# A change to a kernel

A Trainium2 kernel in raw Bass. Each change is traced through the code before it is run; then its result is given, and at the end why.

## The kernel

This version passes the check below.

~~~python
from contextlib import ExitStack
import concourse.bass as bass
from concourse import mybir
F32 = mybir.dt.float32
I32 = mybir.dt.int32
ALU = mybir.AluOpType
ACT = mybir.ActivationFunctionType
AX = mybir.AxisListType
BATCH, FIELDS, DIM = 512, 32, 16
HID = 64
P = 128
TILES = BATCH // P
TCOLS = DIM * P
CH = 512
PC = 2 * CH
KT = FIELDS * HID // P
GR = 4
UNIT = 2
UPJ = KT // UNIT
L0U = 2
DENSE = 16
HOT = ((18, 20, 22, 24), (19, 21, 23, 25), (0, 2), (17, 26), (1,))
HP, HOT_C = 125, 10
HOT_TABLES = [t for group in HOT for t in group]
COLD = [t for t in range(FIELDS) if t not in HOT_TABLES]
def hot_place(t):
    return 2 * DIM * (t % 8 // 2), t // 8, t % 2
assert all(len({hot_place(t)[0] for t in group}) == len(group) for group in HOT)
TOP1, TOP2 = 512, 256
M1, M2 = TOP1 // P, TOP2 // P
X0ROWS = FIELDS + DIM
MADE = 3
ZR = 4
PZR = 2
JOBS = ("L1a", "L0b", "L2a", "L1b", "L0c", "L2b")
POOL_UNITS = {"L1a": 2, "L2a": 2, "L1b": 2, "L2b": 2}
POOL_UNITS_LAST = {"L1a": 3, "L2a": 2, "L1b": 2, "L2b": 2}
POOL_AT = {0: (), 1: (5,), 2: (4, 7), 3: (3, 5, 7)}
GATHERS = {"L1a": 10, "L2a": 5, "L1b": 10, "L2b": 7}
GRANULES = {1: (0, 1, 2, 3), 2: (2, 3, 0, 1)}
def layer(job):
    return int(job[1])
class Counts:
    def __init__(self, last):
        self.last = last
        self.jobs = [j for j in JOBS if not (last and j == "L0c")]
        self.share = POOL_UNITS_LAST if last else POOL_UNITS
        self.dve, self.pool, self.mm, at, pat, mat = {}, {}, {}, 0, 0, 0
        self.dve_ends, self.pool_ends = [], []
        for j in self.jobs:
            self.dve[j], self.pool[j] = at, pat
            self.mm[j] = mat
            if layer(j) == 0:
                self.dve_ends += [mat + n + 1 for n in range(L0U)]
                mat += L0U + 1
            else:
                for pos in range(UPJ):
                    (self.pool_ends if pos in POOL_AT[self.share[j]] else self.dve_ends).append(mat + pos + 1)
                mat += UPJ
            at += L0U if layer(j) == 0 else UPJ - self.share[j]
            pat += self.share.get(j, 0)
        self.dve_units, self.pool_units, self.mm_units = at, pat, mat
    def pool_at(self, job):
        return POOL_AT[self.share[job]]
    def units(self, job):
        n = {True: 0, False: 0}
        for pos in range(UPJ):
            on_pool = pos in self.pool_at(job)
            yield pos, GRANULES[layer(job)][pos // 2], pos % 2, on_pool, n[on_pool]
            n[on_pool] += 1
    def job_number(self, job, i):
        return 6 * i + 2 + self.jobs.index(job)
    def dve_before(self, job, i):
        return L0U + i * BODY.dve_units + self.dve[job]
    def pool_before(self, job, i):
        return i * BODY.pool_units + self.pool[job]
    def used(self, job, i, granule):
        return self.mm_before(job, i) + 2 * GRANULES[layer(job)].index(granule) + 2
    def job_end(self, job, i):
        n = L0U if layer(job) == 0 else UPJ - self.share[job]
        return self.dve_before(job, i) + n, self.pool_before(job, i) + self.share.get(job, 0)
    def mm_before(self, job, i):
        return L0U + 1 + i * BODY.mm_units + self.mm[job]
    def mm_end(self, job, i):
        return self.mm_before(job, i) + (L0U + 1 if layer(job) == 0 else UPJ)
    def mm_when_free(self, job, n, on_pool, i):
        mine, before, ring = (self.pool_ends, BODY.pool_ends, PZR) if on_pool else (self.dve_ends, BODY.dve_ends, ZR)
        u = (self.pool if on_pool else self.dve)[job] + n - ring
        off = mine[u] if u >= 0 else max(before[u] - BODY.mm_units, -L0U)
        return L0U + 1 + i * BODY.mm_units + off
BODY, LAST = Counts(False), Counts(True)
assert BODY.dve_units % ZR == 0 and BODY.pool_units % PZR == 0
assert sum(GATHERS.values()) == FIELDS
def pair_of(job, i):
    return 2 * i + "abc".index(job[2])
def program(nc, dense_ctx, ids, tables, w_top1, b_top1, w_top2, b_top2, w_top3, w0, w1, w2, out):
    ctx = ExitStack()
    with ctx:
        def sb(name, shape, dt=F32):
            return ctx.enter_context(nc.sbuf_tensor(name, shape, dt))
        def sem(name):
            return ctx.enter_context(nc.semaphore(name))
        x0_dram = nc.dram_tensor("x0_dram", (TILES, X0ROWS, TCOLS), F32)
        w0_h2 = nc.dram_tensor("w0_h2", (FIELDS, 2 * FIELDS, HID), F32)
        w0_m2 = nc.dram_tensor("w0_m2", (X0ROWS, FIELDS, HID), F32)
        idx = sb("idx", [P, FIELDS], I32)
        idx1 = sb("idx1", [P, FIELDS], I32)
        emb = sb("emb", [P, FIELDS * DIM])
        dctx = sb("dctx", [P, DENSE])
        ident = sb("ident", [P, P])
        x0t = sb("x0t", [P, 4, P])
        rep = sb("rep", [P, PC])
        shf = sb("shf", [P, 4, PC])
        bc = sb("bc", [P, 6, GR, PC])
        z = sb("z", [P, ZR, UNIT, PC])
        pz = sb("pz", [P, PZR, UNIT, PC])
        z16 = sb("z16", [P, PC])
        xdup = sb("xdup", [P, 2, PC])
        xs = sb("xs", [P, 2, CH])
        zp = sb("zp", [P, 3, 2, P])
        zin = sb("zin", [P, 3, P])
        dense_t = sb("dense_t", [DENSE, P])
        h1 = sb("h1", [P, M1, P])
        h2 = sb("h2", [P, M2, P])
        yrow = sb("yrow", [1, P])
        w0s = sb("w0s", [P, 4, HID])
        w16s = sb("w16s", [P, HID])
        w0a = pz[:, 1, 0, 0:4 * HID].rearrange("p (t k) -> p t k", k=HID)
        w0b = pz[:, 1, 0, 4 * HID:8 * HID].rearrange("p (t k) -> p t k", k=HID)
        w16a = pz[0:DIM, 1, 0, 8 * HID:9 * HID]
        w16b = pz[0:DIM, 1, 0, 9 * HID:10 * HID]
        bc_flat = bc.rearrange("p s t c -> p (s t c)")
        used = 0
        def borrow(words):
            nonlocal used
            used += words
            assert used <= 6 * GR * PC
            return bc_flat[0:HP, used - words:used]
        ids_bc = borrow(P * FIELDS).bitcast(I32).rearrange("p (b t) -> p b t", t=FIELDS)
        row_no = borrow(2 * HOT_C).bitcast(I32).rearrange("p (k c) -> p k c", k=2)
        hot_c = {t: tables[t].shape[0] // HP for t in HOT_TABLES}
        assert all(tables[t].shape[0] == HP * c and c <= HOT_C for t, c in hot_c.items())
        hot_sizes = sorted(set(hot_c.values()))
        assert len(hot_sizes) <= 2
        hot_rows = {t: borrow(c * DIM).rearrange("p (c d) -> p c d", d=DIM) for t, c in hot_c.items()}
        odd_words = sum(c for t, c in hot_c.items() if t % 2) * 2 * DIM
        hot_odd = borrow(odd_words).rearrange("p (c d) -> p c d", d=2 * DIM)
        odd_at = {}
        for t in HOT_TABLES:
            if t % 2:
                odd_at[t] = sum(hot_c[u] for u in odd_at)
        onehot = {t: borrow(c * P).rearrange("p (c b) -> p c b", b=P) for t, c in hot_c.items()}
        x0r = borrow(PC)[0:FIELDS, :]
        pick = borrow(GR * P)[0:FIELDS, :]
        wl = sb("wl", [P, 2, KT, HID])
        wt1 = sb("wt1", [P, 3, TOP1])
        wt1d = sb("wt1d", [DENSE, TOP1])
        wt2 = sb("wt2", [P, M1, TOP2])
        wt3 = sb("wt3", [P, M2])
        bt1 = sb("bt1", [P, M1])
        bt2 = sb("bt2", [P, M2])
        y_ps = ctx.enter_context(nc.psum_tensor("y_ps", [P, 2, CH], F32))
        x_ps = ctx.enter_context(nc.psum_tensor("x_ps", [P, 2, PC], F32))
        t_ps = ctx.enter_context(nc.psum_tensor("t_ps", [P, 4, P], F32))
        m_ps = ctx.enter_context(nc.psum_tensor("m_ps", [P, 4, P], F32))
        hot_ps = [m_ps[:, :, :], y_ps[:, 1, :].rearrange("p (q b) -> p q b", b=P)]
        ids_loaded = sem("ids_loaded")
        ids1_loaded = sem("ids1_loaded")
        dctx_loaded = sem("dctx_loaded")
        ids_spread = sem("ids_spread")
        hot_loaded = [sem(f"hot_loaded{n}") for n in range(len(HOT))]
        hot_zeroed = sem("hot_zeroed")
        numbered = sem("numbered")
        onehot_made = sem("onehot_made")
        hot_mm = sem("hot_mm")
        hot_shifted = sem("hot_shifted")
        hot_summed = sem("hot_summed")
        gathered = sem("gathered")
        x0_transposed = sem("x0_transposed")
        x0t_ready = sem("x0t_ready")
        x0_stored = sem("x0_stored")
        l0_loaded = [sem(f"l0_loaded{n}") for n in range(L0U)]
        l0_first = [sem(f"l0_first{t}") for t in range(4)]
        x0r_loaded = sem("x0r_loaded")
        pick_ready = sem("pick_ready")
        repeated = sem("repeated")
        first_made = sem("first_made")
        bc_loaded = [sem(f"bc_loaded{n}") for n in range(6)]
        z_made = sem("z_made")
        z16_made = sem("z16_made")
        pz_made = sem("pz_made")
        x_ready = sem("x_ready")
        xdup_ready = sem("xdup_ready")
        xs_ready = sem("xs_ready")
        dsum_done = sem("dsum_done")
        zin_ready = sem("zin_ready")
        h1_mm = sem("h1_mm")
        h1_ready = sem("h1_ready")
        h2_mm = sem("h2_mm")
        h2_ready = sem("h2_ready")
        y_mm = sem("y_mm")
        contracted = sem("contracted")
        y_copied = sem("y_copied")
        y_stored = sem("y_stored")
        dense_transposed = sem("dense_transposed")
        dense_ready = sem("dense_ready")
        zeroed = sem("zeroed")
        ident_ready = sem("ident_ready")
        w0_copied = sem("w0_copied")
        w0_loaded = sem("w0_loaded")
        w0_summed = sem("w0_summed")
        w_loaded = sem("w_loaded")
        wt_loaded = sem("wt_loaded")
        def bc_slot(pair_parity, granule):
            return granule + (4 * pair_parity if granule < 2 else 0)
        def bc_count(job, i, granule):
            second = "abc".index(job[2])
            return 32 * (i + 1) if granule < 2 else 32 * (2 * i + second + 1)
        def parity(job):
            return "abc".index(job[2]) % 2
        made_inc = 32 // (2 * GR)
        zero_list = [zp[:], zin[:], z16[:], w16s[:]]
        block = ctx.enter_context(nc.Block())
        @block.sync
        def _(sp):
            def load_l0(base, loaded=[l0_loaded[t // UNIT] for t in range(4)]):
                sp.dma_start(rep[:, :], bass.AP(x0_dram, base, [[0, 4], [TCOLS, FIELDS], [1, PC]])).then_inc(loaded[0], 16)
                for t in range(4):
                    if t == UNIT:
                        sp.dma_start(z16[0:DIM, :], bass.AP(x0_dram, base + DIM * TCOLS, [[TCOLS, DIM], [1, PC]])).then_inc(loaded[t], 16)
                    sp.dma_start(shf[:, t, :], bass.AP(x0_dram, base + 4 * t * TCOLS,
                                                       [[TCOLS, 4], [TCOLS, FIELDS], [1, PC]])).then_inc(loaded[t], 16)
            def load_bc(base, half, granule):
                slot = bc_slot(half, granule)
                for j in range(2):
                    sp.dma_start(bc[HID * j:HID * (j + 1), slot, :, :],
                                 bass.AP(x0_dram, base + j * TCOLS if j else base, [[0, HID], [2 * TCOLS, GR], [1, PC]])).then_inc(bc_loaded[slot], 16)
            def start(tile, half, granule=0):
                return tile * (X0ROWS * TCOLS) + (half * PC + 2 * GR * granule * TCOLS)
            sp.dma_start(idx[:, :], ids[0:P, :]).then_inc(ids_loaded, 16)
            sp.dma_start(ids_bc, bass.AP(ids.tensor, 0, [[0, HP], [FIELDS, P], [1, FIELDS]])).then_inc(ids_spread, 16)
            for n, group in enumerate(HOT):
                for t in group:
                    sp.dma_start(hot_rows[t], tables[t].rearrange("(p c) d -> p c d", p=HP)).then_inc(hot_loaded[n], 16)
            sp.dma_start(idx1[:, :], ids[P:2 * P, :]).then_inc(ids1_loaded, 16)
            sp.dma_start(w0_h2[:, 0:FIELDS, :], w0).then_inc(w0_copied, 16)
            sp.dma_start(w0_h2[:, FIELDS:2 * FIELDS, :], w0).then_inc(w0_copied, 16)
            sp.dma_start(w0_m2[0:FIELDS, :, :], w0).then_inc(w0_copied, 16)
            sp.dma_start(w0_m2[FIELDS:X0ROWS, :, :], w0[0:DIM, :, :]).then_inc(w0_copied, 16)
            for n, w in enumerate((w1, w2)):
                for j in range(2):
                    sp.dma_start(wl[HID * j:HID * (j + 1), n, :, :],
                                 w.rearrange("(t j) h k -> j h t k", j=2)[j]).then_inc(w_loaded, 16)
            sp.wait_ge(w0_copied, 4 * 16)
            for j in range(4):
                rows = slice(FIELDS * j, FIELDS * (j + 1))
                sp.dma_start(w0a[rows, :, :], bass.AP(w0_h2, j * HID, [[(2 * FIELDS + 1) * HID, FIELDS], [4 * HID, 4], [1, HID]])).then_inc(w0_loaded, 16)
                sp.dma_start(w0b[rows, :, :], bass.AP(w0_m2, j * FIELDS * HID, [[(FIELDS + 1) * HID, FIELDS], [4 * FIELDS * HID, 4], [1, HID]])).then_inc(w0_loaded, 16)
            sp.dma_start(w16a, bass.AP(w0_h2, DIM * HID, [[(2 * FIELDS + 1) * HID, DIM], [1, HID]])).then_inc(w0_loaded, 16)
            sp.dma_start(w16b, bass.AP(w0_m2, DIM * FIELDS * HID, [[(FIELDS + 1) * HID, DIM], [1, HID]])).then_inc(w0_loaded, 16)
            for c in range(2):
                sp.dma_start(wt1[HID * c:HID * (c + 1), :, :], w_top1[0:3 * HID, :].rearrange("(l k) n -> k l n", l=3)).then_inc(wt_loaded, 16)
            sp.dma_start(wt1d[:, :], w_top1[3 * HID:3 * HID + DENSE, :]).then_inc(wt_loaded, 16)
            sp.dma_start(wt2[:, :, :], w_top2.rearrange("(t p) n -> p t n", p=P)).then_inc(wt_loaded, 16)
            with nc.allow_non_contiguous_dma(reason="a few hundred words, once"):
                sp.dma_start(wt3[:, :], w_top3.rearrange("(t p) o -> p (t o)", p=P)).then_inc(wt_loaded, 16)
                sp.dma_start(bt1[:, :], b_top1.rearrange("(t p) -> p t", p=P)).then_inc(wt_loaded, 16)
                sp.dma_start(bt2[:, :], b_top2.rearrange("(t p) -> p t", p=P)).then_inc(wt_loaded, 16)
            sp.wait_ge(x0_stored, 2 * 16)
            sp.wait_ge(zeroed, 1 + len(zero_list))
            sp.dma_start(x0r, bass.AP(x0_dram, 0, [[TCOLS, FIELDS], [1, PC]])).then_inc(x0r_loaded, 16)
            load_l0(start(0, 0), l0_first)
            for g in range(4):
                if g != MADE:
                    load_bc(start(0, 0, g), 0, g)
            def body(i, c):
                if not c.last:
                    sp.wait_ge(gathered, 16 * (len(COLD) + FIELDS * (i + 1)))
                    sp.dma_start(idx[:, :], ids[bass.ds((i + 2) % TILES * P, P), :]).then_inc(ids_loaded, 16)
                sp.wait_ge(contracted, c.mm_before("L1a", i))
                sp.dma_start(dctx[:, :], dense_ctx[bass.ds(i * P, P), :]).then_inc(dctx_loaded, 16)
                load_l0(start(i, 1))
                load_bc(start(i, 1, 0), 1, 0)
                load_bc(start(i, 1, 1), 1, 1)
                for g in (2, 3):
                    sp.wait_ge(contracted, c.used("L2a", i, g))
                    load_bc(start(i, 1, g), 1, g)
                if c.last:
                    return
                sp.wait_ge(x0_stored, 2 * 16 * (i + 2))
                load_l0(start(i + 1, 0))
                sp.wait_ge(contracted, c.mm_end("L2a", i))
                load_bc(start(i + 1, 0, 0), 0, 0)
                load_bc(start(i + 1, 0, 1), 0, 1)
                for g in (2, 3):
                    sp.wait_ge(contracted, c.used("L2b", i, g))
                    load_bc(start(i + 1, 0, g), 0, g)
            with sp.Fori(0, TILES - 1) as i:
                body(i, BODY)
            body(TILES - 1, LAST)
            sp.wait_ge(y_stored, 16 * (TILES + 1))
        @block.gpsimd
        def _(pool):
            pool.memset(ident[:, :], 0.0).then_inc(zeroed, 1)
            for t in zero_list:
                pool.memset(t, 0.0).then_inc(zeroed, 1)
            pool.memset(xs[:, 1, :], 0.0).then_inc(xs_ready, 1)
            pool.memset(dense_t[:, :], 0.0).then_inc(dense_ready, 1)
            pool.wait_ge(zeroed, 1)
            pool.affine_select(out=ident[:, :], in_=ident[:, :], compare_op=ALU.not_equal, fill=1.0,
                               base=0, pattern=[[-1, P]], channel_multiplier=1).then_inc(ident_ready, 1)
            for k, c in enumerate(hot_sizes):
                pool.iota(row_no[:, k, 0:c], pattern=[[1, c]], base=0, channel_multiplier=c).then_inc(numbered, 1)
            def gather(ts, idx=idx):
                for t in ts:
                    pool.indirect_dma_start(out=emb[:, DIM * t:DIM * (t + 1)], out_offset=None, in_=tables[t],
                                            in_offset=bass.IndirectOffsetOnAxis(ap=idx[:, t:t + 1], axis=0)).then_inc(gathered, 16)
            pool.wait_ge(hot_zeroed, 1)
            pool.wait_ge(ids_loaded, 16)
            gather(COLD)
            pool.wait_ge(ids1_loaded, 16)
            pool.wait_ge(x0_transposed, 1)
            gather(range(FIELDS), idx1)
            def body(i, c):
                got = 0
                for job in ("L1a", "L2a", "L1b", "L2b"):
                    src = layer(job) - 1
                    if c.share[job]:
                        pool.wait_ge(xdup_ready, 2 * pair_of(job, i) + src + 1)
                    for _, g, half, on_pool, n in c.units(job):
                        if not on_pool:
                            continue
                        slot = (c.pool[job] + n) % PZR
                        bslot = bc_slot(parity(job), g)
                        if job == "L1a" and n == 1 and not c.last:
                            pool.wait_ge(ids_loaded, 16 * (i + 2))
                            pool.wait_ge(x0_transposed, i + 2)
                        pool.wait_ge(bc_loaded[bslot], bc_count(job, i, g))
                        pool.wait_ge(contracted, c.mm_when_free(job, n, True, i))
                        pool.tensor_tensor(out=pz[:, slot, :, :],
                                           in0=xdup[:, src, None, :].broadcast_to([P, UNIT, PC]),
                                           in1=bc[:, bslot, UNIT * half:UNIT * (half + 1), :], op=ALU.mult).then_inc(pz_made, 1)
                    if not c.last:
                        with pool.If(i < TILES - 2):
                            gather(range(got, got + GATHERS[job]))
                        got += GATHERS[job]
            with pool.Fori(0, TILES - 1) as i:
                body(i, BODY)
            body(TILES - 1, LAST)
        @block.vector
        def _(dve):
            def l0_units(p, slot0, free):
                for n in range(L0U):
                    dve.wait_ge(l0_loaded[n], 3 * 16 * p)
                    dve.wait_ge(contracted, free[n])
                    dve.tensor_tensor(out=z[:, (slot0 + n) % ZR, :, :], in0=rep[:, None, :].broadcast_to([P, UNIT, PC]),
                                      in1=shf[:, UNIT * n:UNIT * (n + 1), :], op=ALU.mult).then_inc(z_made, 1)
                dve.tensor_tensor(out=z16[0:DIM, :], in0=rep[0:DIM, :], in1=z16[0:DIM, :], op=ALU.mult).then_inc(z16_made, 1)
            def dsum(number, par, lay, pr):
                dve.wait_ge(xs_ready, number + 1)
                dve.tensor_reduce(out=zp[:, lay, pr, :], in_=xs[:, par, :].rearrange("p (d b) -> p b d", b=P),
                                  op=ALU.add, axis=AX.X).then_inc(dsum_done, 1)
            def zadd(lay, number, mlps):
                dve.wait_ge(dsum_done, number + 1)
                if mlps is not None:
                    dve.wait_ge(h1_mm, mlps)
                dve.tensor_tensor(out=zin[:, lay, :], in0=zp[:, lay, 0, :], in1=zp[:, lay, 1, :], op=ALU.add).then_inc(zin_ready, 1)
            for area in (emb[:, :], hot_odd, hot_ps[0], hot_ps[1]):
                dve.memset(area, 0.0).then_inc(hot_zeroed, 1)
            dve.wait_ge(numbered, len(hot_sizes))
            dve.wait_ge(ids_spread, 16)
            for t in HOT_TABLES:
                k, c = hot_sizes.index(hot_c[t]), hot_c[t]
                dve.tensor_tensor(out=onehot[t], in0=ids_bc[:, None, :, t].broadcast_to([HP, c, P]),
                                  in1=row_no[:, k, 0:c, None].broadcast_to([HP, c, P]), op=ALU.is_equal).then_inc(onehot_made, 1)
            dve.wait_ge(zeroed, 1 + len(zero_list))
            dve.wait_ge(w0_loaded, 10 * 16)
            dve.tensor_copy(w0s[0:FIELDS, 0, :], w0a[0:FIELDS, 0, :]).then_inc(w0_summed, 1)
            dve.tensor_tensor(out=w0s[0:FIELDS, 1:4, :], in0=w0a[0:FIELDS, 1:4, :], in1=w0b[0:FIELDS, 1:4, :], op=ALU.add).then_inc(w0_summed, 1)
            for j in range(1, 4):
                rows = slice(FIELDS * j, FIELDS * (j + 1))
                dve.tensor_tensor(out=w0s[rows, :, :], in0=w0a[rows, :, :], in1=w0b[rows, :, :], op=ALU.add).then_inc(w0_summed, 1)
            dve.tensor_tensor(out=w16s[0:DIM, :], in0=w16a, in1=w16b, op=ALU.add).then_inc(w0_summed, 1)
            dve.wait_ge(ident_ready, 1)
            dve.tensor_copy(pick.rearrange("m (r n) -> m r n", n=HID),
                            ident[0:FIELDS, 2 * GR * MADE:2 * GR * (MADE + 1), None].broadcast_to([FIELDS, 2 * GR, HID])).then_inc(pick_ready, 1)
            dve.wait_ge(hot_mm, len(HOT))
            dve.tensor_copy(x0t[:, :, :], hot_ps[0]).then_inc(hot_summed, 1)
            dve.wait_ge(hot_summed, 1)
            dve.tensor_tensor(out=x0t[:, :, :], in0=x0t[:, :, :], in1=hot_ps[1], op=ALU.add).then_inc(hot_summed, 1)
            dve.wait_ge(hot_summed, 2)
            dve.wait_ge(x0_transposed, 1)
            dve.tensor_tensor(out=x0t[:, :, :], in0=x0t[:, :, :], in1=t_ps[:, :, :], op=ALU.add).then_inc(x0t_ready, 1)
            for t in range(4):
                dve.wait_ge(l0_first[t], 16 * (2 if t in (0, UNIT) else 1))
                if t == UNIT:
                    dve.tensor_tensor(out=z16[0:DIM, :], in0=rep[0:DIM, :], in1=z16[0:DIM, :], op=ALU.mult).then_inc(z16_made, 1)
                dve.tensor_tensor(out=z[:, t // UNIT, t % UNIT, :], in0=rep[:, :], in1=shf[:, t, :],
                                  op=ALU.mult).then_inc(z_made if t % UNIT else first_made, 1)
            dsum(1, 0, 0, 0)
            def body(i, c):
                def units(job, hooks):
                    if layer(job) == 0:
                        l0_units(pair_of(job, i), L0U + c.dve[job], [c.mm_when_free(job, n, False, i) for n in range(L0U)])
                        return
                    src = layer(job) - 1
                    dve.wait_ge(x_ready, 2 * pair_of(job, i) + src + 1)
                    for _, g, half, on_pool, n in c.units(job):
                        if on_pool:
                            continue
                        if n in hooks:
                            hooks[n]()
                        bslot = bc_slot(parity(job), g)
                        dve.wait_ge(bc_loaded[bslot], bc_count(job, i, g))
                        dve.wait_ge(contracted, c.mm_when_free(job, n, False, i))
                        dve.tensor_tensor(out=z[:, (L0U + c.dve[job] + n) % ZR, :, :],
                                          in0=x_ps[:, src, None, :].broadcast_to([P, UNIT, PC]),
                                          in1=bc[:, bslot, UNIT * half:UNIT * (half + 1), :], op=ALU.mult).then_inc(z_made, 1)
                def sums(job, lay, pr, mlps=None):
                    def run():
                        number = c.job_number(job, i)
                        dsum(number, c.jobs.index(job) % 2, lay, pr)
                        if mlps is not None:
                            zadd(lay, number, mlps)
                    return run
                def sums_before():
                    dsum(6 * i + 1, 1, 2, 1)
                    zadd(2, 6 * i + 1, None)
                units("L1a", {3: sums_before})
                units("L0b", {})
                units("L2a", {2: sums("L1a", 1, 0), 5: sums("L0b", 0, 1, i + 1)})
                units("L1b", {3: sums("L2a", 2, 0)})
                if not c.last:
                    units("L0c", {})
                    units("L2b", {2: sums("L1b", 1, 1, i + 1), 5: sums("L0c", 0, 0)})
                else:
                    units("L2b", {3: sums("L1b", 1, 1, i + 1)})
                    sums("L2b", 2, 1, i + 1)()
            with dve.Fori(0, TILES - 1) as i:
                body(i, BODY)
            body(TILES - 1, LAST)
        @block.scalar
        def _(act):
            def spread(bank, src):
                for dst, done in ((x_ps, x_ready), (xdup, xdup_ready)):
                    for c in range(2):
                        for half in range(2):
                            op = act.activation(dst[HID * half:HID * (half + 1), src, CH * c:CH * (c + 1)],
                                                y_ps[HID * c:HID * (c + 1), bank, :], ACT.Relu)
                    op.then_inc(done, 1)
            def keep(bank, par):
                act.activation(xs[:, par, :], y_ps[:, bank, :], ACT.Relu).then_inc(xs_ready, 1)
            def copy_x0(tile):
                act.wait_ge(x0_transposed, tile + 1)
                act.activation(x0t[:, :, :], t_ps[:, :, :], ACT.Copy).then_inc(x0t_ready, 1)
            def store_x0(tile):
                act.wait_ge(x0t_ready, tile + 1)
                for row, quarters in ((0, 4), (FIELDS, 2)):
                    dst = bass.AP(x0_dram, tile * (X0ROWS * TCOLS) + row * TCOLS, [[P, P], [8 * TCOLS, quarters], [1, P]])
                    act.dma_start(dst, x0t[:, 0:quarters, :]).then_inc(x0_stored, 16)
            def evac(i, c, job):
                number = c.job_number(job, i)
                par = c.jobs.index(job) % 2
                act.wait_ge(contracted, c.mm_end(job, i))
                if layer(job) < 2:
                    spread(par, layer(job))
                act.wait_ge(dsum_done, number - 1)
                keep(par, par)
            def top1(n):
                act.wait_ge(h1_mm, n + 1)
                for m in range(M1):
                    op = act.activation(h1[:, m, :], m_ps[:, m, :], ACT.Relu, bias=bt1[:, m:m + 1])
                op.then_inc(h1_ready, 1)
            def top2(n):
                act.wait_ge(h2_mm, n + 1)
                for m in range(M2):
                    op = act.activation(h2[:, m, :], m_ps[:, m, :], ACT.Relu, bias=bt2[:, m:m + 1])
                op.then_inc(h2_ready, 1)
            def top3(n, block_row):
                act.wait_ge(y_mm, n + 1)
                act.activation(yrow[:, :], m_ps[0:1, 0, :], ACT.Copy).then_inc(y_copied, 1)
                act.wait_ge(y_copied, n + 1)
                act.dma_start(out[bass.ds(block_row * P, P), :].rearrange("b o -> o b"), yrow[:, :]).then_inc(y_stored, 16)
            act.wait_ge(hot_zeroed, 2)
            for n, group in enumerate(HOT):
                act.wait_ge(hot_loaded[n], 16 * len(group))
                for t in group:
                    if t % 2:
                        act.activation(hot_odd[:, odd_at[t]:odd_at[t] + hot_c[t], DIM:2 * DIM], hot_rows[t], ACT.Copy).then_inc(hot_shifted, 1)
            store_x0(0)
            act.wait_ge(zeroed, 1 + len(zero_list))
            act.wait_ge(wt_loaded, 7 * 16)
            for h in range(2 * GR):
                act.wait_ge(repeated, h + 1)
                act.activation(bc[:, bc_slot(0, MADE), h // 2, CH * (h % 2):CH * (h % 2 + 1)], x_ps[:, 1, CH * (h % 2):CH * (h % 2 + 1)],
                               ACT.Copy).then_inc(bc_loaded[bc_slot(0, MADE)], made_inc)
            act.wait_ge(contracted, L0U + 1)
            keep(0, 0)
            spread(0, 0)
            def body(i, c):
                if not c.last:
                    act.wait_ge(x0_stored, 2 * 16 * (i + 1))
                    copy_x0(i + 1)
                    store_x0(i + 1)
                evac(i, c, "L1a")
                top1(i)
                evac(i, c, "L0b")
                top2(i)
                evac(i, c, "L2a")
                top3(i, (i + TILES - 1) % TILES)
                act.wait_ge(dense_transposed, i + 1)
                act.wait_ge(h1_mm, i + 1)
                act.activation(dense_t[:, :], m_ps[0:DENSE, 1, :], ACT.Copy).then_inc(dense_ready, 1)
                evac(i, c, "L1b")
                if not c.last:
                    evac(i, c, "L0c")
                evac(i, c, "L2b")
                act.wait_ge(y_stored, 16 * (i + 1))
            with act.Fori(0, TILES - 1) as i:
                body(i, BODY)
            body(TILES - 1, LAST)
            top1(TILES)
            top2(TILES)
            top3(TILES, TILES - 1)
        @block.tensor
        def _(pe):
            def tile_mms(bank, weights, products, start, stop):
                for c in range(2):
                    op = pe.matmul(y_ps[HID * c:HID * (c + 1), bank, :], weights, products[:, CH * c:CH * (c + 1)],
                                   start=start, stop=stop)
                return op
            def l0_job(first, p, slot0, bank):
                for n in range(L0U):
                    pe.wait_ge(z_made, first + n + 1)
                    for t in range(UNIT):
                        op = tile_mms(bank, w0s[:, UNIT * n + t, :], z[:, (slot0 + n) % ZR, t, :], n == 0 and t == 0, False)
                    op.then_inc(contracted, 1)
                pe.wait_ge(z16_made, p + 1)
                tile_mms(bank, w16s[:, :], z16[:, :], False, True).then_inc(contracted, 1)
            def transposes(tile):
                pe.wait_ge(gathered, 16 * (len(COLD) + FIELDS * tile))
                pe.wait_ge(x0t_ready, tile)
                for q in range(4):
                    op = pe.transpose(t_ps[:, q, :], emb[:, P * q:P * (q + 1)], ident[:, :])
                op.then_inc(x0_transposed, 1)
            pe.wait_ge(hot_zeroed, 4)
            done = odd = 0
            for n, group in enumerate(HOT):
                done += len(group)
                odd += sum(t % 2 for t in group)
                pe.wait_ge(hot_loaded[n], 16 * len(group))
                if odd:
                    pe.wait_ge(hot_shifted, odd)
                pe.wait_ge(onehot_made, done)
                for c in range(HOT_C):
                    for t in group:
                        if c < hot_c[t]:
                            row, q, upper = hot_place(t)
                            rows = hot_odd[:, odd_at[t] + c, :] if upper else hot_rows[t][:, c, :]
                            width = 2 * DIM if upper else DIM
                            op = pe.matmul(hot_ps[upper][row:row + width, q, :], rows, onehot[t][:, c, :], start=c == 0, stop=c == hot_c[t] - 1)
                op.then_inc(hot_mm, 1)
            pe.wait_ge(ident_ready, 1)
            pe.wait_ge(zeroed, 1 + len(zero_list))
            transposes(0)
            pe.wait_ge(w0_summed, 6)
            pe.wait_ge(w_loaded, 4 * 16)
            pe.wait_ge(pick_ready, 1)
            pe.wait_ge(x0r_loaded, 16)
            for h in range(2 * GR):
                if h >= 2:
                    pe.wait_ge(bc_loaded[bc_slot(0, MADE)], (h - 1) * made_inc)
                cols = slice(CH * (h % 2), CH * (h % 2 + 1))
                pe.matmul(x_ps[:, 1, cols], pick[:, P * (h // 2):P * (h // 2 + 1)], x0r[:, cols], start=True, stop=True).then_inc(repeated, 1)
            for t in range(4):
                pe.wait_ge(z_made if t % UNIT else first_made, t // UNIT + 1)
                if t == UNIT:
                    pe.wait_ge(z16_made, 1)
                    tile_mms(0, w16s[:, :], z16[:, :], False, False).then_inc(contracted, 1)
                op = tile_mms(0, w0s[:, t, :], z[:, t // UNIT, t % UNIT, :], t == 0, t == 3)
                if t % UNIT:
                    op.then_inc(contracted, 1)
            pe.wait_ge(wt_loaded, 7 * 16)
            pe.wait_ge(xdup_ready, 1)
            def mlp1_begin(n):
                pe.wait_ge(zin_ready, 3 * n)
                pe.wait_ge(dense_ready, n + 1)
                for m in range(M1):
                    cols = slice(P * m, P * (m + 1))
                    pe.matmul(m_ps[:, m, :], wt1d[:, cols], dense_t[:, :], start=m == 0, stop=False, skip_group_check=True)
                    for lay in range(2):
                        pe.matmul(m_ps[:, m, :], wt1[:, lay, cols], zin[:, lay, :], start=False, stop=False, skip_group_check=True)
            def mlp1_end(n):
                pe.wait_ge(zin_ready, 3 * n + 1)
                for m in range(M1):
                    op = pe.matmul(m_ps[:, m, :], wt1[:, 2, P * m:P * (m + 1)], zin[:, 2, :], start=False, stop=True, skip_group_check=True)
                op.then_inc(h1_mm, 1)
            def mlp1(n):
                pe.wait_ge(zin_ready, 3 * n + 1)
                pe.wait_ge(dense_ready, n + 1)
                for m in range(M1):
                    cols = slice(P * m, P * (m + 1))
                    for lay in range(3):
                        pe.matmul(m_ps[:, m, :], wt1[:, lay, cols], zin[:, lay, :], start=lay == 0, stop=False)
                    op = pe.matmul(m_ps[:, m, :], wt1d[:, cols], dense_t[:, :], start=False, stop=True)
                op.then_inc(h1_mm, 1)
            def mlp2(n):
                pe.wait_ge(h1_ready, n + 1)
                for m in range(M2):
                    for t in range(M1):
                        op = pe.matmul(m_ps[:, m, :], wt2[:, t, P * m:P * (m + 1)], h1[:, t, :], start=t == 0, stop=t == M1 - 1)
                op.then_inc(h2_mm, 1)
            def mlp3(n):
                pe.wait_ge(h2_ready, n + 1)
                for t in range(M2):
                    op = pe.matmul(m_ps[0:1, 0, :], wt3[:, t:t + 1], h2[:, t, :], start=t == 0, stop=t == M2 - 1)
                op.then_inc(y_mm, 1)
            def dense(i):
                pe.wait_ge(dctx_loaded, 16 * (i + 1))
                pe.wait_ge(y_copied, i + 1)
                pe.transpose(m_ps[0:DENSE, 1, :], dctx[:, :], ident[:, :]).then_inc(dense_transposed, 1)
            def body(i, c):
                def job(name, middle=None, at=4):
                    number = c.job_number(name, i)
                    bank = c.jobs.index(name) % 2
                    pe.wait_ge(xs_ready, number - 1)
                    if layer(name) == 0:
                        l0_job(c.dve_before(name, i), pair_of(name, i), L0U + c.dve[name], bank)
                        return
                    for pos, g, half, on_pool, n in c.units(name):
                        if pos == at and middle:
                            middle()
                        if on_pool:
                            pe.wait_ge(pz_made, c.pool_before(name, i) + n + 1)
                            src = pz[:, (c.pool[name] + n) % PZR, :, :]
                        else:
                            pe.wait_ge(z_made, c.dve_before(name, i) + n + 1)
                            src = z[:, (L0U + c.dve[name] + n) % ZR, :, :]
                        for t in range(UNIT):
                            op = tile_mms(bank, wl[:, layer(name) - 1, GR * g + UNIT * half + t, :], src[:, t, :],
                                          pos == 0 and t == 0, pos == UPJ - 1 and t == UNIT - 1)
                        op.then_inc(contracted, 1)
                job("L1a", middle=None if c.last else lambda: transposes(i + 1))
                mlp1(i)
                job("L0b")
                mlp2(i)
                job("L2a")
                mlp3(i)
                job("L1b", middle=lambda: dense(i))
                if not c.last:
                    job("L0c")
                job("L2b", middle=(lambda: mlp1_begin(TILES)) if c.last else None, at=UPJ - 1)
            with pe.Fori(0, TILES - 1) as i:
                body(i, BODY)
            body(TILES - 1, LAST)
            mlp1_end(TILES)
            mlp2(TILES)
            mlp3(TILES)
def kernel(**inputs):
    import numpy as np
    import concourse.bacc as bacc
    from concourse.bass_utils import run_bass_kernel_spmd
    nc = bacc.Bacc("TRN2", target_bir_lowering=False, num_devices=1, dynamic_dma_scratch_size=8192)
    arrays, args = {}, {}
    for name, value in inputs.items():
        a = np.ascontiguousarray(value)
        arrays[f"in_{name}"] = a
        args[name] = nc.dram_tensor(f"in_{name}", a.shape, mybir.dt.from_np(a.dtype), kind="ExternalInput").ap()
    out = nc.dram_tensor("out_0", (BATCH, 1), F32, kind="ExternalOutput").ap()
    program(nc, args["dense_ctx"], args["ids"], [args[f"tbl_{t}"] for t in range(FIELDS)],
            args["W_top1"], args["b_top1"], args["W_top2"], args["b_top2"], args["W_top3"],
            args["L0_rec_W0"], args["L0_rec_W1"], args["L0_rec_W2"], out)
    return run_bass_kernel_spmd(nc, [arrays], core_ids=[0]).results[0]["out_0"]
~~~

## The check

Each version is built for the chip and then run in the instruction-level simulator with its race detector on. The run must end, and the outputs must be finite and agree with the reference within bounds. A version can fail by a data race, a semaphore race, a deadlock, NaN or inf, wrong values, a read of memory that it has not written, or a refusal by the build. The simulator fills memory that was never written with NaN and refuses most reads of bytes that still belong to an earlier tile.

## Change 1, to the kernel above

~~~diff
--- before.py
+++ after.py
@@ -150,8 +150,9 @@
             if t % 2:
                 odd_at[t] = sum(hot_c[u] for u in odd_at)
         onehot = {t: borrow(c * P).rearrange("p (c b) -> p c b", b=P) for t, c in hot_c.items()}
-        x0r = borrow(PC)[0:FIELDS, :]
-        pick = borrow(GR * P)[0:FIELDS, :]
+        used += GR * P
+        assert used <= 6 * GR * PC
+        pick = bc_flat[:, used - GR * P:used]
         wl = sb("wl", [P, 2, KT, HID])
         wt1 = sb("wt1", [P, 3, TOP1])
         wt1d = sb("wt1d", [DENSE, TOP1])
@@ -181,7 +182,7 @@
         x0_stored = sem("x0_stored")
         l0_loaded = [sem(f"l0_loaded{n}") for n in range(L0U)]
         l0_first = [sem(f"l0_first{t}") for t in range(4)]
-        x0r_loaded = sem("x0r_loaded")
+        rep_loaded = sem("rep_loaded")
         pick_ready = sem("pick_ready")
         repeated = sem("repeated")
         first_made = sem("first_made")
@@ -223,8 +224,8 @@
         block = ctx.enter_context(nc.Block())
         @block.sync
         def _(sp):
-            def load_l0(base, loaded=[l0_loaded[t // UNIT] for t in range(4)]):
-                sp.dma_start(rep[:, :], bass.AP(x0_dram, base, [[0, 4], [TCOLS, FIELDS], [1, PC]])).then_inc(loaded[0], 16)
+            def load_l0(base, loaded=[l0_loaded[t // UNIT] for t in range(4)], rep_loaded=l0_loaded[0]):
+                sp.dma_start(rep[:, :], bass.AP(x0_dram, base, [[0, 4], [TCOLS, FIELDS], [1, PC]])).then_inc(rep_loaded, 16)
                 for t in range(4):
                     if t == UNIT:
                         sp.dma_start(z16[0:DIM, :], bass.AP(x0_dram, base + DIM * TCOLS, [[TCOLS, DIM], [1, PC]])).then_inc(loaded[t], 16)
@@ -268,8 +269,7 @@
                 sp.dma_start(bt2[:, :], b_top2.rearrange("(t p) -> p t", p=P)).then_inc(wt_loaded, 16)
             sp.wait_ge(x0_stored, 2 * 16)
             sp.wait_ge(zeroed, 1 + len(zero_list))
-            sp.dma_start(x0r, bass.AP(x0_dram, 0, [[TCOLS, FIELDS], [1, PC]])).then_inc(x0r_loaded, 16)
-            load_l0(start(0, 0), l0_first)
+            load_l0(start(0, 0), l0_first, rep_loaded)
             for g in range(4):
                 if g != MADE:
                     load_bc(start(0, 0, g), 0, g)
@@ -382,7 +382,9 @@
                 dve.tensor_tensor(out=w0s[rows, :, :], in0=w0a[rows, :, :], in1=w0b[rows, :, :], op=ALU.add).then_inc(w0_summed, 1)
             dve.tensor_tensor(out=w16s[0:DIM, :], in0=w16a, in1=w16b, op=ALU.add).then_inc(w0_summed, 1)
             dve.wait_ge(ident_ready, 1)
-            dve.tensor_copy(pick.rearrange("m (r n) -> m r n", n=HID),
+            dve.memset(pick, 0.0).then_inc(pick_ready, 1)
+            dve.wait_ge(pick_ready, 1)
+            dve.tensor_copy(pick[0:FIELDS, :].rearrange("m (r n) -> m r n", n=HID),
                             ident[0:FIELDS, 2 * GR * MADE:2 * GR * (MADE + 1), None].broadcast_to([FIELDS, 2 * GR, HID])).then_inc(pick_ready, 1)
             dve.wait_ge(hot_mm, len(HOT))
             dve.tensor_copy(x0t[:, :, :], hot_ps[0]).then_inc(hot_summed, 1)
@@ -391,8 +393,9 @@
             dve.wait_ge(hot_summed, 2)
             dve.wait_ge(x0_transposed, 1)
             dve.tensor_tensor(out=x0t[:, :, :], in0=x0t[:, :, :], in1=t_ps[:, :, :], op=ALU.add).then_inc(x0t_ready, 1)
+            dve.wait_ge(rep_loaded, 16)
             for t in range(4):
-                dve.wait_ge(l0_first[t], 16 * (2 if t in (0, UNIT) else 1))
+                dve.wait_ge(l0_first[t], 16 * (2 if t == UNIT else 1))
                 if t == UNIT:
                     dve.tensor_tensor(out=z16[0:DIM, :], in0=rep[0:DIM, :], in1=z16[0:DIM, :], op=ALU.mult).then_inc(z16_made, 1)
                 dve.tensor_tensor(out=z[:, t // UNIT, t % UNIT, :], in0=rep[:, :], in1=shf[:, t, :],
@@ -490,13 +493,17 @@
             store_x0(0)
             act.wait_ge(zeroed, 1 + len(zero_list))
             act.wait_ge(wt_loaded, 7 * 16)
-            for h in range(2 * GR):
+            def keep_repeat(h):
                 act.wait_ge(repeated, h + 1)
-                act.activation(bc[:, bc_slot(0, MADE), h // 2, CH * (h % 2):CH * (h % 2 + 1)], x_ps[:, 1, CH * (h % 2):CH * (h % 2 + 1)],
-                               ACT.Copy).then_inc(bc_loaded[bc_slot(0, MADE)], made_inc)
+                cols = slice(CH * (h % 2), CH * (h % 2 + 1))
+                act.activation(bc[:, bc_slot(0, MADE), h // 2, cols], x_ps[:, 1, cols], ACT.Copy).then_inc(bc_loaded[bc_slot(0, MADE)], made_inc)
+            for h in range(6):
+                keep_repeat(h)
             act.wait_ge(contracted, L0U + 1)
             keep(0, 0)
             spread(0, 0)
+            for h in (6, 7):
+                keep_repeat(h)
             def body(i, c):
                 if not c.last:
                     act.wait_ge(x0_stored, 2 * 16 * (i + 1))
@@ -529,6 +536,9 @@
                     op = pe.matmul(y_ps[HID * c:HID * (c + 1), bank, :], weights, products[:, CH * c:CH * (c + 1)],
                                    start=start, stop=stop)
                 return op
+            def keep_warm(n):
+                for _ in range(n):
+                    pe.matmul(x_ps[:, 0, 0:CH], ident[:, :], zp[:, 0:2, :, :], start=True, stop=True)
             def l0_job(first, p, slot0, bank):
                 for n in range(L0U):
                     pe.wait_ge(z_made, first + n + 1)
@@ -543,6 +553,8 @@
                 for q in range(4):
                     op = pe.transpose(t_ps[:, q, :], emb[:, P * q:P * (q + 1)], ident[:, :])
                 op.then_inc(x0_transposed, 1)
+            pe.wait_ge(ident_ready, 1)
+            pe.wait_ge(zeroed, 1 + len(zero_list))
             pe.wait_ge(hot_zeroed, 4)
             done = odd = 0
             for n, group in enumerate(HOT):
@@ -560,26 +572,35 @@
                             width = 2 * DIM if upper else DIM
                             op = pe.matmul(hot_ps[upper][row:row + width, q, :], rows, onehot[t][:, c, :], start=c == 0, stop=c == hot_c[t] - 1)
                 op.then_inc(hot_mm, 1)
-            pe.wait_ge(ident_ready, 1)
-            pe.wait_ge(zeroed, 1 + len(zero_list))
             transposes(0)
+            keep_warm(9)
             pe.wait_ge(w0_summed, 6)
             pe.wait_ge(w_loaded, 4 * 16)
-            pe.wait_ge(pick_ready, 1)
-            pe.wait_ge(x0r_loaded, 16)
-            for h in range(2 * GR):
+            def repeat(h):
                 if h >= 2:
                     pe.wait_ge(bc_loaded[bc_slot(0, MADE)], (h - 1) * made_inc)
                 cols = slice(CH * (h % 2), CH * (h % 2 + 1))
-                pe.matmul(x_ps[:, 1, cols], pick[:, P * (h // 2):P * (h // 2 + 1)], x0r[:, cols], start=True, stop=True).then_inc(repeated, 1)
-            for t in range(4):
+                pe.matmul(x_ps[:, 1, cols], pick[:, P * (h // 2):P * (h // 2 + 1)], rep[:, cols], start=True, stop=True).then_inc(repeated, 1)
+            def l0_first_tile(t):
                 pe.wait_ge(z_made if t % UNIT else first_made, t // UNIT + 1)
-                if t == UNIT:
-                    pe.wait_ge(z16_made, 1)
-                    tile_mms(0, w16s[:, :], z16[:, :], False, False).then_inc(contracted, 1)
                 op = tile_mms(0, w0s[:, t, :], z[:, t // UNIT, t % UNIT, :], t == 0, t == 3)
                 if t % UNIT:
                     op.then_inc(contracted, 1)
+            pe.wait_ge(pick_ready, 2)
+            pe.wait_ge(rep_loaded, 16)
+            for h in range(3):
+                repeat(h)
+            l0_first_tile(0)
+            repeat(3)
+            repeat(4)
+            l0_first_tile(1)
+            repeat(5)
+            pe.wait_ge(z16_made, 1)
+            tile_mms(0, w16s[:, :], z16[:, :], False, False).then_inc(contracted, 1)
+            l0_first_tile(2)
+            l0_first_tile(3)
+            repeat(6)
+            repeat(7)
             pe.wait_ge(wt_loaded, 7 * 16)
             pe.wait_ge(xdup_ready, 1)
             def mlp1_begin(n):
~~~

### Trace

1. The diff, hunk by hunk.
- `x0r` goes. `pick` becomes `bc_flat[:, used - GR * P:used]`, 512 words on all 128 partitions.
- Semaphore `x0r_loaded` becomes `rep_loaded`.
- `load_l0` gains a parameter for the semaphore of the `rep` DMA, by default `l0_loaded[0]`.
- The `x0r` DMA goes. The first `load_l0` passes `rep_loaded`.
- Vector: memset of `pick`, a wait, then the copy into rows 0..31, so `pick_ready` reaches 2.
- Vector: a wait on `rep_loaded`; the count for `l0_first[0]` falls to 16.
- Scalar: copies 0..5 into bc slot 3, then `keep` and `spread`, then copies 6 and 7.
- Tensor: new `keep_warm` writing `x_ps[:, 0, 0:CH]` from `ident` and `zp`.
- Tensor: the ident and zeroed waits move ahead of the hot matmuls.
- Tensor: nine warm matmuls; `repeat(h)` reads `rep` in place of `x0r`; repeats are interleaved with the first layer-0 tiles, and 6 and 7 come after tile 3.

2. Space and shape of `pick`. The borrowed total drops by 1024 words, since `x0r` is gone, so the assert on `used` is weaker than before. Stationary `pick[:, P*(h//2):...]` is 128x128 and moving `rep[:, cols]` is 128x512, which is one fp32 bank of output. Contraction now runs over 128 partitions. Rows 32..127 of `pick` are zero by the memset, and rows 32..127 of `rep` come from the DMA pattern `[[0, 4], [TCOLS, FIELDS], [1, PC]]`, which fills 4*32 = 128 partitions with finite copies. The product is therefore the same selection as before. PE waits `pick_ready` 2 (memset plus copy) and `rep_loaded` 16 before the first read. Closed.

3. Vector order on `pick`: memset increments to 1, `dve.wait_ge(pick_ready, 1)`, then the copy increments to 2. The overlapping write is separated by a completion wait. The memset touches words past `onehot`, which no hot matmul reads. Closed.

4. Counts of the load semaphores. First tile: `rep` gives `rep_loaded` 16; `shf` 0 gives `l0_first[0]` 16; `l0_first[2]` gets `z16` and `shf` 2, 32; the others 16. Vector waits 16, 32 for `t == UNIT`, 16, and `rep_loaded` 16. Later tiles: `l0_loaded[0]` receives `rep`, `shf` 0 and `shf` 1 = 48; `l0_loaded[1]` receives `z16`, `shf` 2 and `shf` 3 = 48. These match `3 * 16 * p`.

5. Can Tensor and Scalar deadlock? `made_inc` is 32/8 = 4. `repeat(2)` needs 4 on `bc_loaded[3]`, `repeat(3)` 8, `repeat(4)` 12, `repeat(5)` 16, `repeat(6)` 20, `repeat(7)` 24. Copies 0..5 supply 4..24, each needing only `repeated` h+1. Then Scalar waits `contracted` 3, which comes from tile 1, the `z16` pair and tile 3, all ahead of `repeat(6)`. `repeat(6)` and `repeat(7)` need only copies 4 and 5. Copies 6 and 7 follow `spread`. No cycle. The final value is 32, which L1a's granule 3 waits for.

6. The moved waits `ident_ready` 1 and `zeroed` 5: Pool issues the memsets and the affine_select before its `hot_zeroed` wait, with no wait on Tensor. No cycle.

7. `keep_warm`: it reads `zp[:, 0:2, :, :]`, 2*2*128 = 512 columns, zeroed under the `zeroed` wait, and writes one 2 KiB bank. The first Vector write to `zp` is `dsum(1, 0, 0, 0)`, after `xs_ready` 2, which comes from `keep(0, 0)` after `contracted` 3. Tensor matmuls complete in program order, as the Trainium skill's TensorE page says, so the nine are complete by then. Scalar's `spread(0, 0)` into `x_ps[:, 0]` is behind the same wait.

8. PSUM while Scalar and Tensor overlap: `repeat(6)` and `repeat(7)` write the two banks of `x_ps[:, 1]`. Scalar meanwhile reads `y_ps[:, 0]` and writes the banks of `x_ps[:, 0]`. Before `repeat(6)` rewrites the first bank, copy 4 is awaited (20); before `repeat(7)`, copy 5 (24). L1a's Vector products read `x_ps[:, 0]` first. Layer 1's `spread` into `x_ps[:, 1]` is later on Scalar, behind copies 6 and 7. The bank clears of the repeats do not touch the open group in `y_ps[:, 0]`. Closed.

9. `rep` used to be read by Vector only. Now Tensor reads it up to `repeat(7)`. Who next writes `rep`, and behind what? In the sync body at i = 0: `sp.wait_ge(gathered, 16 * (len(COLD) + FIELDS * (i + 1)))`, the `idx` DMA, `sp.wait_ge(contracted, c.mm_before("L1a", i))`, the `dctx` DMA, then `load_l0(start(i, 1))`, whose first instruction is the DMA into `rep[:, :]`. `mm_before("L1a", 0)` is `L0U + 1 + 0 + 0` = 3.

10. Does `contracted` 3 cover the repeats? Increments: `l0_first_tile(1)` makes 1, the `z16` pair 2, `l0_first_tile(3)` 3. In the Tensor stream, `repeat(6)` and `repeat(7)` follow `l0_first_tile(3)`. Value 3 thus says that tiles 0..3 and repeats 0..5 are done and says nothing of 6 and 7. Those two increment only `repeated`, which Scalar alone waits on.

11. Is there another path from `repeat(7)` to that DMA? The `gathered` wait needs 19 + 32 gathers. Pool issues them after `ids1_loaded` and `x0_transposed` 1, from the `transposes(0)` that precedes the repeats. The earlier sync waits are `x0_stored` and `zeroed`. None depends on `repeated`, on `bc_loaded[3]` or on a later `contracted`. Nothing orders the DMA write of `rep` with the reads `rep[:, cols]` in `repeat(6)` and `repeat(7)`. `repeat(6)` reads columns 0..511, `repeat(7)` 512..1023, on all 128 partitions, and the DMA writes all of it with the second half of the columns (`half * PC`). If the DMA lands first, the last quarter of bc slot 3 is made from the wrong columns.

12. Does `pick` have the same exposure? The sync queue goes on to load slots 4 and 5 behind the same value 3. `pick` lies just past the `onehot` areas, in a slot that depends on the table sizes, which are not printed. If it lies in slot 4 or 5, that load also races with the two repeats. The finding of step 11 does not need this.

13. Weighing: shapes, counts, PSUM banks and the interleaved waits hold. The fault is the unordered pair on `rep`: Tensor reads in `repeat(6)` and `repeat(7)` against the DMA released at `contracted` 3. The missing order exists on every schedule, though the accesses may fall apart in time because of the `gathered` wait. Wrong values would be the consequence if the bytes changed in time; a detector that goes by ordering reports the race first. The forecast is a data race on `rep`.

Verdict before the run: it fails with a data race (chance of passing: 8 in 100).

### Result

The version failed with a data race.

~~~text
RaceCondition: Single-core race (core 0)
WRITE(rep) without proper synchronization with prior op READ(rep) which is PE instruction #144, but this WRITE is only synchronized with PE instructions through #143. The current op is SDMA packets on HWDGE queue of SP (qSPDynamicHW) engines 0,1,2,3 (#55 on engine 0).
Prior Instruction I-1485 :  PE Matmult wait:S[bc_loaded3]>=20 out=[dt.float32@x_ps_set+1024:[[2048, 128], [1, 512]]] in=[dt.float32@rep_set:[[1024, 128], [1, 512]], dt.float32@bc_set+22516:[[24576, 128], [1, 128]]] start_tensor_calc=True stop_tensor_calc=True tile_size=(128, 128) tile_position=(0, 0)  update:S[repeated]++1
Current Instruction I-151 :  SP DMACopy out=[dt.float32@rep_set:[[1024, 128], [1, 1], [1, 1024]], R64[SP_bcreg0_lo:SP_bcreg0_hi]] in=[dt.float32@x0_dram_set:R[SP_tmp_149][[0, 4], [2048, 32], [1, 1024]], R64[SP_bcreg0_lo:SP_bcreg0_hi]] queue=qSPDynamicHW mode=Copy oob_is_err=True cce_op=AluOpType.bypass single_packet=False ant_dge_precooked=False  update:S[l0_loaded0]+=16
~~~

## Trying a fix

Steps 9-11 found it: PE #144, waiting `bc_loaded3` at 20, is `repeat(6)`; the `rep` DMA is ordered only through #143. By 22516, `pick` spans words 22132..22643, in slot 5, realising step 12. One `repeated` wait at 8 on sync covers both.

~~~diff
--- before.py
+++ after.py
@@ -296,4 +296,5 @@
                     sp.wait_ge(contracted, c.used("L2b", i, g))
                     load_bc(start(i + 1, 0, g), 0, g)
+            sp.wait_ge(repeated, 2 * GR)
             with sp.Fori(0, TILES - 1) as i:
                 body(i, BODY)
~~~

`repeated` reaches exactly 8 when `repeat(7)` completes, so every body DMA, including those into `rep` and slot 5, follows all eight reads. The new risk is a deadlock: the repeats need Scalar copies 0..5, weights and first-tile loads, all issued by sync before this wait, and no DMA from the body. No later increment disturbs the count. A further fault hidden behind the first seems unlikely, since the remaining waits and PSUM banks hold. Chance of passing: 91 in 100.

The patched version passed the check.

The run confirms that order behind `repeated` 8 clears the report. It does not test slot 5 alone, and the patched version was not run on a chip. The wait cures the fault: all eight repeats have finished reading `rep` and `pick` before either is overwritten. Of what the try lists, Scalar issues its copies 0..5 itself; sync issues the weights and the first-tile loads. The wait also holds the first body's `idx` and `dctx` DMAs, which touch neither buffer; placed directly before `load_l0(start(i, 1))` in the body, it would spare them (not run).

## Why change 1 failed

The deciding rule comes from the message: a semaphore value orders a later write only behind the instructions that its counted increments follow. Before the change the repeats read `x0r`, which no `load_l0` wrote, and all eight preceded the increments of `contracted`.

A chip has the same missing order. The `gathered` wait ahead of the load may keep the two apart in time, but it does not order them (not run).

The trace in hindsight. The forecast was right, and steps 9 to 11 decided it. Step 11 is false in one clause that does not touch the finding: only the 32 later gathers come after `ids1_loaded` and `x0_transposed` 1, while the 19 of `gather(COLD)` are issued before those waits. Its list of earlier sync waits also leaves out `w0_copied`, which does not depend on the repeats either.

Step 12 left its doubt open because the table sizes are not printed; the operand address in the message settles it. Slots are 4096 words and slot 5 begins at 20480, so `load_bc(start(i, 1, 1), 1, 1)` writes over `pick` behind the same value 3. In the failing version nothing orders that write with the last two repeats; the run stopped before reporting it.

To carry over. When instructions are moved past the one whose semaphore releases a buffer's next writer, or are given that buffer as a new operand, recount what the awaited value still covers for every buffer they read or write, and whether another wait orders the rest.
